# A change to a kernel

A Trainium2 kernel in raw Bass. Each change is traced through the code before it is run; then its result is given, and at the end why.

## The inputs

From the reference program:

~~~python
kernel_name = 'mk_lm_tower_d1_tok_ids768_r4_43e9fb'
~~~

The reference program's inputs, by name, type and shape:

~~~text
x: int32 [64, 128]
L0_tok_weight: float32 [50257, 192]
L0_attn_gate1: float32 []
L0_attn_in_proj_w: float32 [1030, 192]
L0_attn_conv_w: float32 [640, 4]
L0_attn_conv_b: float32 [640]
L0_attn_dt_bias: float32 [6]
L0_attn_A_log: float32 [6]
L0_attn_D: float32 [6]
L0_attn_norm_w: float32 [384]
L0_attn_out_proj_w: float32 [192, 384]
L0_ffn_Wsc: float32 [192, 4]
L0_ffn_bsc: float32 [4]
L0_ffn_W1c: float32 [4, 192, 768]
L0_ffn_b1c: float32 [4, 768]
L0_ffn_W2c: float32 [4, 768, 192]
L0_ffn_b2c: float32 [4, 192]
L0_ffn_Wsu: float32 [192, 4]
L0_ffn_bsu: float32 [4]
L0_ffn_W1u: float32 [4, 192, 768]
L0_ffn_b1u: float32 [4, 768]
L0_ffn_W2u: float32 [4, 768, 192]
L0_ffn_b2u: float32 [4, 192]
~~~

## The kernel

This version passes the check below. Parts that the changes do not touch are left out, as marked.

~~~python
from contextlib import ExitStack
import concourse.bass as bass
from concourse import mybir
F32 = mybir.dt.float32
I32 = mybir.dt.int32
BF16 = mybir.dt.bfloat16
ALU = mybir.AluOpType
ACT = mybir.ActivationFunctionType
AX = mybir.AxisListType
ds = bass.ds
P = 128
SEQS, L = 64, 128
NT = SEQS * L
D = 192
DB = D - P
GS = 4
NG = SEQS // GS
# ... lines 18 to 23 left out
F = 768
FC = F // P
FH = F // 2
NE = 4
CAP = NT // NE
LIST = NT
NLIST = NE * LIST + 2 * P
LINE = 16
DUMMY = NT
UT = 2
# ... lines 34 to 50 stand in the diff
LAST_SSD = NG + 1
KNOWN = 5
KNOWN_ROWS = GL * (2 * KNOWN - 1)
SW = 32
MAGIC = 12582912.0
QMAX, QEPS, LNEPS = 127.0, 1e-8, 1e-5
NO_SLOT = 40000.0
HPB = HEADS // 2
# ... lines 59 to 65 stand in the diff
def wait_apart(eng, sem, value, marks):
    if not (isinstance(value, int) and value <= 0):
        eng.wait_ge(sem, value)
        if not isinstance(value, int):
            eng.sem_inc(marks, 1)
class Chain:
    def __init__(self, eng, sem, turn, steps):
        self.eng, self.sem, self.base, self.steps, self.n = eng, sem, turn * steps, steps, 0
    def __call__(self, ins, marks=None):
        self.n += 1
        ins.then_inc(self.sem, 1)
        if marks is None:
# ... lines 78 to 83 stand in the diff
    if g is None or (g % 2 == 1 and g < NG - 1):
        return None
    return (g + 1) // 2, max(g - 1, 0) if g % 2 == 0 else g
def listed_turn(t):
    g = t - 5 if t <= LAST_SSD else t - 4
# ... lines 89 to 91 left out
def listed(p, n):
    groups = [1] + [2] * (NG // 2 - 1) + [1]
    return 16 * GS * sum(groups[p:n:2])
# ... lines 95 to 98 left out
def pipeline(body, turns=LAST_SSD + 1):
    for t in range(turns):
        body(t, *groups(t))
def build(nc, A, out):
    with ExitStack() as ctx:
        def sb(name, shape, dt=F32, c=ctx):
            return c.enter_context(nc.sbuf_tensor(name, shape, dt))
        def sem(name):
# ... lines 107 to 109 left out
        hr_dram = nc.dram_tensor("hr_dram", [NT + P, 2 * D], F32, kind="Internal").ap()
# ... lines 111 to 132 left out
        turn_of = [sb(f"turn_of{m}", [1, 2, 2 * TT[m] + 2], I32) for m in range(2)]
# ... lines 134 to 165 left out
        hx = sb("hx", [P, 4, GS, D], c=a)
# ... lines 167 to 178 left out
        hr = sb("hr", [P, 2, GS, 2 * D], c=a)
# ... lines 180 to 188 left out
        ids, ids_s = sb("ids", [P, 2, UT, LINE], I32), sb("ids_s", [P, 2, UT, LINE], I32)
        xg = sb("xg", [P, 2, UT, 2 * D])
        w1a_t, w1b_t = sb("w1a_t", [P, 2, F]), sb("w1b_t", [P, 2, FH])
        fx_a, fx_b = sb("fx_a", [P, TL]), sb("fx_b", [P, TL])
        ht = sb("ht", [P, 2, FC, TL])
        osb, res = sb("osb", [P, 2, UT, D]), sb("res", [P, 2, UT, D])
        og = sb("og", [P, 2, UT, D])
# ... lines 196 to 201 stand in the diff
        NC = NE * SEQS + NE
        cnt_a, cnt_b, ones_b, lt_b = (sb(n, [P, w], BF16) for n, w in (("cnt_a", NC), ("cnt_b", NC), ("ones_b", P), ("lt_b", P)))
        w1a_u = sb("w1a_u", [P, NE * F])
        w1b_u = sb("w1b_u", [P, NE * FH])
        w2s_u = sb("w2s_u", [P, NE * FC * D])
        b1s_u, b2s_u = sb("b1s_u", [P, NE * FC]), sb("b2s_u", [P, NE * D])
        tp, mm0, mm1, sg0, sg1, cx, yb, misc = (bank(n) for n in ("tp", "mm0", "mm1", "sg0", "sg1", "cx", "yb", "misc"))
# ... lines 209 to 211 left out
        hid, outp = ((mm0, mm1), (sg0, sg1)), (cx, yb)
        PFC, OUTC = 0, 128
        s_ids, s_wa, s_wc, s_wu, s_fill = sem("token_ids"), sem("weights_a"), sem("weights_c"), sem("weights_u"), sem("lists_filled")
        s_clear = sem("fill_values")
        s_const, s_prep, s_pe_, s_sig = sem("constants"), sem("prepared"), sem("exp_a_log"), sem("exp_gate")
        s_idx, s_q, s_rd = sem("gather_index"), sem("quant_scale"), sem("rounded")
        s_gath = [sem(f"gathered{p}") for p in range(2)]
        s_vr = sem("var1_s")
        s_ve, s_rstd, s_rs1, s_xn, s_hx = sem("stats1"), sem("rstd1_s"), sem("norm1_s"), sem("xn_s"), sem("hx_s")
        s_tr1, s_xt = sem("transposed1"), sem("xt_s")
        s_mm, s_ci, s_cv, s_xbc, s_z = sem("projected"), sem("conv_started"), sem("conv_done"), sem("xbc_s"), sem("z_s")
        s_zc = sem("z_copied")
        s_nr2 = sem("norm2_s")
        s_dab, s_u, s_dt = sem("dt_abs"), sem("dt_exp"), sem("dt_s")
        s_side, s_sdc, s_sdt = sem("side_products"), sem("side_copied"), sem("side_transposed")
        s_ct, s_rows, s_sg, s_e, s_cx, s_xd, s_m, s_yp, s_yd, s_y2 = (sem(n) for n in (
            "step_sums", "step_sum_rows", "seg_sums", "decays", "cb_and_x", "xd_s", "mixed", "y_product", "y_read", "y_gated"))
        s_sq, s_sd, s_rs, s_o, s_h1, s_ve2, s_rstd2, s_xn2 = (sem(n) for n in (
            "y_squared", "side_values", "rms", "out_product", "h1_s", "stats2", "rstd2_s", "xn2_s"))
        s_d, s_el, s_oh, s_pf, s_dest = (sem(n) for n in (
            "logits", "router_exp", "one_hot", "prefixes", "dest_s"))
        s_st = [sem(f"stored{p}") for p in range(2)]
        s_sc = [sem(f"listed{p}") for p in range(2)]
        c_pool = sem("pool_chain")
        ch = {n: sem(f"chain_{n}") for n in STEPS}
        s_cmp, s_cnt, s_tab, s_slot = sem("compared"), sem("counted"), sem("tiles_listed"), sem("slots_found")
        s_su = [sem(f"listed_u{p}") for p in range(2)]
        s_dts, s_free = sem("dt_values"), sem("stage_a_done")
        s_early = sem("early_units_listed")
        marks_dve, marks_pe, marks_pool, marks_act, marks_sp = (
            sem(f"marks_{n}") for n in ("dve", "pe", "pool", "act", "sp"))
        c_setup, c_find = sem("chain_setup"), sem("chain_lists")
        block = ctx.enter_context(nc.Block())
        hr_by_seq = hr_dram[0:NT, :].rearrange("(b l) c -> l b c", l=L)
        s_mean, s_wot, s_wots, s_fused, s_wy = (sem(n) for n in (
            "route_means", "w_out_transposed", "w_out_turned", "route_fused", "route_weights"))
        s_xw, s_lg = sem("route_from_x"), sem("route_values")
        n_wa = 16 * 21
        n_w = 16 * (2 + 4 * NE)
        f_w, f_t, f_x, f_m1, f_ge, f_m2, f_r, f_o = (sem(n) for n in (
            "unit_weights", "unit_transposed", "unit_x", "unit_hidden_product", "unit_gelu", "tile_out_product",
            "unit_rest", "tile_out"))
        f_id, f_is, f_g, f_og, f_s = ([sem(f"{n}{v}") for v in range(2)] for n in (
# ... lines 255 to 257 left out
        def turn(m, i, turn_, body):
            for v in range(2):
                body(m, i, v, turn_)
        def turns(eng, m, start, before, body):
            n = turn_count(eng, m)
            with eng.Fori(start, TT[m]) as i:
                with eng.If(i < n):
                    turn(m, i, i if m == 0 else i + before, body)
            return n
        def unit_back(m, i, v, before, lag):
            if lag == 1 and v == 1:
                return m, i, 0
            if m == 1 and isinstance(i, int) and i == 0:
                m, i = 0, before
            return m, i - 1, (v - lag) % 2
        def load_biases(eng, to, names, done):
            for dst_, name in zip(to, names):
                eng.dma_start(dst_[:, :], A[name]).then_inc(done, 16)
        def load_expert(eng, e, to, names, done):
            w1a_, w1b_, w2_ = to
            w1, w2 = (A[n] for n in names)
            eng.dma_start(w1a_[:, ds(e * F, F)], w1[ds(e, 1), 0:P, :].rearrange("e p f -> p (e f)")).then_inc(done, 16)
            for n in range(2):
                eng.dma_start(w1b_[n * DB:(n + 1) * DB, ds(e * FH, FH)],
                              w1[ds(e, 1), P:D, n * FH:(n + 1) * FH].rearrange("e p f -> p (e f)")).then_inc(done, 16)
            eng.dma_start(w2_[:, ds(e * FC * D, FC * D)].rearrange("p (c n) -> p c n", c=FC),
                          w2[ds(e, 1), :, :].rearrange("e (c p) n -> p (e c) n", p=P)).then_inc(done, 16)
        def experts_sp(sp, store):
            def lists_ready(m):
# ... lines 287 to 291 left out
                else:
                    for p in range(2):
                        sp.wait_ge(s_su[p], 16 * (LIST_V[p] * LIST_T + (1 - p) * (SEQS - sum(LIST_V) * LIST_T)))
            def load_ids(to, m, i, v, done):
                row = sp.value_load(turn_of[m][0:1, 0, ds(2 * i + v, 1)], min_val=0, max_val=NLIST - TL)
                rows = (list_c, list_u)[m][ds(row, TL), :].rearrange("(p t) o -> p t o", t=UT)
                sp.dma_start(to[:, v, :, :], rows).then_inc(done, 16)
            before = [0]
            def body(m, i, v, turn_):
                wait_apart(sp, f_g[v], 16 * UT * turn_, marks_sp)
                load_ids(ids, m, i, v, f_id[v])
                if not (isinstance(turn_, int) and turn_ < 1):
                    wait_apart(sp, f_s[v], 16 * UT * (turn_ - 1), marks_sp)
                    bm, bi, bv = unit_back(m, i, v, before[0], 2)
# ... lines 306 to 323 left out
            for v in range(2):
                wait_apart(sp, f_s[v], 16 * UT * (before[0] + n - 1), marks_sp)
# ... lines 326 to 366 left out
        def _(pool):
            chain = [0]
            def link(ins):
                chain[0] += 1
                ins.then_inc(c_pool, 1)
                pool.wait_ge(c_pool, chain[0])
# ... lines 373 to 413 left out
            def body(t, g1, g2, g3, g4, g5):
# ... lines 415 to 438 left out
                def route_y():
                    if g4 is None:
                        return
                    to = lgt[:, (g4 + 1) % RING, :, :]
# ... lines 443 to 446 left out
                def route():
                    if g4 is None:
                        return
                    to = lgt[:, (g4 + 1) % RING, :, :]
# ... lines 451 to 463 left out
                def list_tokens(part=None):
# ... lines 465 to 467 left out
                    b, first = of
# ... lines 469 to 472 left out
                    for j in range(n) if part is None else range(part * n // 2, (part + 1) * n // 2):
                        nc.gpsimd.indirect_dma_start(
                            out=list_c[:, :], out_offset=bass.IndirectOffsetOnAxis(ap=desti[:, p, j:j + 1], axis=0),
                            in_=tok[:, GS * first + j, :], in_offset=None).then_inc(s_sc[p], 16)
# ... lines 477 to 499 left out
                route_x()
                route_y()
                gate_y(2)
                norm2()
                list_tokens(1)
# ... lines 505 to 517 stand in the diff
                wait_apart(pool, f_id[v], 16 * (turn_ + 1), marks_pool)
                if m == 0 or isinstance(i, int):
                    wait_apart(pool, f_r, unit - 1, marks_pool)
                wait_apart(pool, f_t, unit - 1, marks_pool)
                rows = hr_dram[0:KNOWN_ROWS, :] if isinstance(unit, int) and unit < EARLY else hr_dram[:, :]
                for t in range(UT):
# ... lines 524 to 526 left out
            def gather_out(v, turn_):
                wait_apart(pool, f_is[v], 16 * (turn_ + 1), marks_pool)
                wait_apart(pool, f_r, 2 * turn_ + v - 1, marks_pool)
                for t in range(UT):
# ... lines 531 to 534 left out
            def scatter_unit(v, turn_):
                wait_apart(pool, f_is[v], 16 * (turn_ + 1), marks_pool)
                for t in range(UT):
                    wait_apart(pool, f_o, UT * (2 * turn_ + v) + t + 1, marks_pool)
                    nc.gpsimd.indirect_dma_start(
                        out=out_rows, out_offset=bass.IndirectOffsetOnAxis(ap=ids_s[:, v, t, 0:1], axis=0),
                        in_=osb[:, v, t, :], in_offset=None, bounds_check=NT - 1, oob_is_err=False).then_inc(f_s[v], 16)
            def common_landed():
                for v in range(2):
                    wait_apart(pool, f_s[v], 16 * UT * before[0], marks_pool)
            def unit_body(m, i, v, turn_):
                gather_unit(m, i, v, turn_)
                back = turn_ - 2 + v
                if not (isinstance(back, int) and back < 0):
# ... lines 549 to 555 stand in the diff
            nc.gpsimd.memset(zrow[:, :], 0.0)
            norm1(0)
            nc.gpsimd.memset(fill[:, :], DUMMY).then_inc(s_clear, 1)
            pool.wait_ge(s_clear, 1)
            pipeline(body)
            rms, route_y, norm2, list_tokens = body(NG + 2, *groups(NG + 2))
            rms()
            route_y()
            unit_body(0, 1, 0, 1)
# ... lines 565 to 569 left out
            unit_body(0, 2, 0, 2)
            list_tokens()
            unit_body(0, 2, 1, 2)
            turn(0, 3, 3, unit_body)
            for p in range(2):
                wait_apart(pool, s_st[p], CREDIT + 16 * (NG // 2), marks_pool)
            with pool.Fori(4, LISTING) as i:
# ... lines 577 to 583 stand in the diff
            before[0] = turns(pool, 0, LISTING + LIST_T, 0, unit_body)
            pool.wait_ge(s_tab, 2)
            turn(1, 0, before[0], unit_body)
            n1 = turn_count(pool, 1)
            with pool.Fori(1, TT[1]) as i:
# ... lines 589 to 603 left out
            for v in range(2):
                wait_apart(pool, f_s[v], 16 * UT * n, marks_pool)
        @block.scalar
        def _(act):
# ... lines 608 to 616 left out
            def body(t, g1, g2, g3, g4, g5):
# ... lines 618 to 714 left out
                def exp_logits():
                    if batch(g5) is None:
                        return
                    b, first = batch(g5)
# ... lines 719 to 759 left out
            def copy_x(unit):
                act.wait_ge(f_t, unit + 1)
# ... lines 762 to 771 left out
            def gelus(m, i, v, unit):
                b1_ = (b1s, b1s_u)[m]
                e = act.value_load(turn_of[m][0:1, 1, ds(2 * i + v, 1)], min_val=0, max_val=NE - 1)
                for step, chunks in enumerate(((0, 1, 3, 4), (2, 5))):
                    wait_apart(act, f_m1, 2 * unit + step + 1, marks_act)
# ... lines 777 to 780 left out
                    last.then_inc(f_ge, 1)
            def unit_body(m, i, v, turn_):
                unit = 2 * turn_ + v
                if not (isinstance(unit, int) and unit < 1):
                    gelus(*unit_back(m, i, v, before[0], 1), unit - 1)
                copy_x(unit)
# ... lines 787 to 820 left out
        def _(pe):
            mmul = nc.tensor.matmul
# ... lines 823 to 825 left out
            mmul(misc[:, 0:2 * NE], ones[0:DB, :], wr_b[:, :], start=False, stop=True).then_inc(s_mean, 1)
# ... lines 827 to 832 left out
            for c in range(ZT):
                to = misc[:, OUTC + 2 * NE * c:OUTC + 2 * NE * (c + 1)]
# ... lines 835 to 837 left out
            def transpose_x(v, turn_):
                pe.wait_ge(f_g[v], 16 * UT * (turn_ + 1))
# ... lines 840 to 843 left out
            def body(t, g1, g2, g3, g4, g5):
# ... lines 845 to 856 left out
                def step_sums():
# ... lines 858 to 861 left out
                    mmul(sg1[:, HPB * P:(HPB + 1) * P], drep[:, :], le[:, :], start=True, stop=True).then_inc(s_ct, 1)
# ... lines 863 to 898 left out
                def side_back():
# ... lines 900 to 908 left out
                    nc.tensor.transpose(misc[:, 0:P], side_s[:, :], ident[:, :]).then_inc(s_sdt, 1)
                def project(m):
# ... lines 911 to 925 left out
                    if m % 2 == 1:
                        for n in range(2):
                            r, c0 = slice(n * DB, (n + 1) * DB), column(m - 1 + n)
                            mmul(tile_bank(g2, m - 1 + n)[:, :], win_b[r, c0:c0 + P], xt_b[r, p, :], start=False, stop=True).then_inc(s_mm, 1)
# ... lines 930 to 941 left out
                def to_tp(half):
                    if g1 is None:
                        return
                    rows, c0 = (P, DB)[half], half * P
# ... lines 946 to 956 left out
                def prefixes():
# ... lines 958 to 960 left out
                    b, first = of
# ... lines 962 to 1019 left out
                project(6)
                cbx(3)
                out_product(1)
                to_tp(1)
                step_sums()
                project(7)
# ... lines 1026 to 1048 stand in the diff
                    wait(pe, f_o, UT * (unit - 1) + t + 1)
# ... lines 1050 to 1081 stand in the diff
            pe.wait_ge(s_early, 1)
            pe.wait_ge(s_zc, ZT * NG)
            pe.wait_ge(s_e, GS * NG)
            hidden_product(0, 0, 0, nothing)
            side, side_back, out_product, prefixes = body(NG + 2, *groups(NG + 2))
            side()
            pe.wait_ge(s_sdc, NG + 2)
            transpose_x(1, 0)
            side_back()
            out_product(0)
            hidden_product(0, 1, 1, nothing)
# ... lines 1093 to 1121 stand in the diff
            ts, tt, stt = v.tensor_scalar, v.tensor_tensor, v.scalar_tensor_tensor
            n_setup = [0]
            def link(ins):
                n_setup[0] += 1
                ins.then_inc(c_setup, 1)
                dve.wait_ge(c_setup, n_setup[0])
# ... lines 1128 to 1135 left out
            def norm_stats(x, st, mv, minus, var, link):
                link(row_stats(x, st, mv, link))
                ts(var, mv[:, :, 1], LNEPS, None, ALU.add)
                return ts(minus, mv[:, :, 0], -1.0, None, ALU.mult)
            def quantise(g):
                p, link = g % 2, Chain(dve, ch["quant"], g, STEPS["quant"])
                dve.wait_ge(s_gath[p], 64 * (g // 2 + 1))
                link(v.tensor_reduce(q1[:, 0, :], gath[:, p, :, :], AX.X, ALU.max, apply_absolute_value=True))
                wait(dve, s_rs1, g)
                link(ts(q1[:, 1, :], q1[:, 0, :], 1.0 / QMAX, QEPS, ALU.mult, ALU.max))
                wait(dve, s_rd, g)
                v.reciprocal(q1[:, 2, :], q1[:, 1, :]).then_inc(s_q, 1)
                link.end()
            def clip(g):
                p, link = g % 2, Chain(dve, ch["clip"], g, STEPS["clip"])
# ... lines 1151 to 1163 left out
            ts(nega[:, :], nega[:, :], -1.0, None, ALU.mult).then_inc(s_prep, 1)
# ... lines 1165 to 1171 left out
            v.tensor_copy(ysq[0:DB, 1, 0:ZT * P], cx[0:DB, 0:ZT * P]).then_inc(s_wots, 1)
            v.memset(wy[:, :, :], 0.0)
            def body(t, g1, g2, g3, g4, g5):
# ... lines 1175 to 1183 left out
                def side_read():
# ... lines 1185 to 1191 left out
                    v.tensor_copy(sd[:, slot, :, :], misc[:, 0:P].rearrange("p (j r) -> p j r", j=GS)[:, :, 0:SIDE]).then_inc(s_sd, 1)
# ... lines 1193 to 1199 left out
                def softplus():
# ... lines 1201 to 1218 left out
                    for jj in range(2):
                        for rep in range(2):
                            to = drep[:, :].rearrange("p (q b r) -> p q b r", q=2, b=2)
# ... lines 1222 to 1227 left out
                def conv(m):
# ... lines 1229 to 1234 left out
                    for back in range(1, TAPS):
                        ins = stt(out=dst_[:, :, back:L], in0=src[:, :, 0:L - back],
# ... lines 1237 to 1240 left out
                    ins.then_inc(s_cv, 1)
# ... lines 1242 to 1280 left out
                def stats2():
# ... lines 1282 to 1285 left out
                    norm_stats(lambda j: hr[:, g4 % 2, j, 0:D], st2, mv2, minus2[:, :], var2[:, :],
                               chains["h1"]).then_inc(s_ve2, 1)
                    chains["h1"].end()
                def logits():
# ... lines 1290 to 1293 left out
                    at = (first5 + 1) % RING
# ... lines 1295 to 1300 left out
                def pick():
# ... lines 1302 to 1304 left out
                    at = slice(GS * first5, GS * (g5 + 1))
# ... lines 1306 to 1313 left out
                    v.tensor_reduce(more[:, :], oh[:, 0:n5, 0, :].rearrange("p j e -> p e j"), AX.X, ALU.add).then_inc(s_oh, 1)
# ... lines 1315 to 1319 left out
                def places():
# ... lines 1321 to 1323 left out
                    b, first = of
# ... lines 1325 to 1387 left out
                if t == 0:
                    dve.wait_ge(s_fused, 1)
                    v.tensor_copy(wy[:, :, R8:R8 + 2 * NE],
                                  misc[:, OUTC:OUTC + ZT * 2 * NE].rearrange("p (c e) -> p c e", c=ZT)).then_inc(s_wy, 1)
# ... lines 1392 to 1395 left out
            def step_on(ins):
                nf[0] += 1
                ins.then_inc(c_find, 1)
                dve.wait_ge(c_find, nf[0])
            def turn_table(m, counts):
                if m == 1:
                    step_on(tt(lst[:, 0, :], counts, base_e[:, :], ALU.subtract))
                step_on(ts(lst[:, 1, :], lst[:, 0, :], float(TL - 1), 1.0 / TL, ALU.add, ALU.mult))
                step_on(ts(lst[:, 1, :], lst[:, 1, :], 0.5 - 0.5 / TL, MAGIC, ALU.subtract, ALU.add))
                step_on(ts(lst[:, 1, :], lst[:, 1, :], MAGIC, None, ALU.subtract))
                if m == 0:
                    step_on(tt(lst[:, 1, :], lst[:, 1, :], taken[:, :], ALU.subtract))
                    step_on(ts(lst[:, 2, 0:1], lst[:, 1, 0:1], float(EARLY), None, ALU.add))
                else:
                    step_on(ts(lst[:, 1, 0:1], lst[:, 1, 0:1], 1.0, None, ALU.max))
                    step_on(v.tensor_copy(lst[:, 2, 0:1], lst[:, 1, 0:1]))
                for e in range(1, NE):
                    step_on(tt(lst[:, 2, e:e + 1], lst[:, 2, e - 1:e], lst[:, 1, e:e + 1], ALU.add))
                step_on(ts(lst[:, 3, :], lst[:, 1, :], -float(TL), float(LIST), ALU.mult, ALU.add))
                at = slice(EARLY if m == 0 else 0, 2 * TT[m] + 2)
                r = trow[:, :, at]
                if m == 0:
                    step_on(tt(start_c[:, 0:NE - 1], taken[:, 1:NE], taken[:, 0:NE - 1], ALU.subtract))
                    step_on(stt(out=lst[:, 3, 0:NE - 1], in0=start_c[:, 0:NE - 1], scalar=float(TL), in1=lst[:, 3, 0:NE - 1],
                                op0=ALU.mult, op1=ALU.add))
                    step_on(ts(start_c[:, NE - 1:NE], taken[:, 0:1], -float(EARLY), float(TL), ALU.add, ALU.mult))
                    step_on(ts(r[:, 1, :], r[:, 0, :], float(TL), start_c[:, NE - 1:NE], ALU.mult, ALU.add))
                else:
                    step_on(ts(r[:, 1, :], r[:, 0, :], float(TL), None, ALU.mult))
                step_on(v.memset(r[:, 2, :], 0.0))
                for e in range(NE - 1):
                    step_on(ts(r[:, 3, :], r[:, 0, :], lst[:, 2, e:e + 1], None, ALU.is_ge))
                    tt(r[:, 2, :], r[:, 2, :], r[:, 3, :], ALU.add)
                    step_on(stt(out=r[:, 1, :], in0=r[:, 3, :], scalar=lst[:, 3, e:e + 1], in1=r[:, 1, :],
                             op0=ALU.mult, op1=ALU.add))
                v.tensor_copy(turn_of[m][:, 0, at], r[:, 1, :])
                v.tensor_copy(turn_of[m][:, 1, at], r[:, 2, :])
                step_on(ts(lst[:, 0, 0:1], lst[:, 2, NE - 1:NE], 1.0, 0.5, ALU.add, ALU.mult))
                step_on(ts(lst[:, 0, 0:1], lst[:, 0, 0:1], 0.25, MAGIC, ALU.subtract, ALU.add))
                ts(turns_n[m][:, :], lst[:, 0, 0:1], MAGIC, float(LEAST[m]), ALU.subtract, ALU.subtract).then_inc(s_tab, 1)
            def early_units():
# ... lines 1437 to 1439 left out
                step_on(ts(early[:, 1, :], early[:, 1, :], 0.5 - 0.5 / TL, MAGIC, ALU.subtract, ALU.add))
                step_on(ts(early[:, 1, :], early[:, 1, :], MAGIC, None, ALU.subtract))
# ... lines 1442 to 1444 left out
                step_on(ts(early[:, 3, :], early[:, 1, :], -float(TL), float(LIST), ALU.mult, ALU.add))
                r = trow[:, :, 0:EARLY]
                step_on(ts(r[:, 1, :], r[:, 0, :], float(TL), None, ALU.mult))
                step_on(v.memset(r[:, 2, :], 0.0))
                for e in range(NE - 1):
                    step_on(ts(r[:, 3, :], r[:, 0, :], early[:, 2, e:e + 1], None, ALU.is_ge))
                    tt(r[:, 2, :], r[:, 2, :], r[:, 3, :], ALU.add)
                    step_on(stt(out=r[:, 1, :], in0=r[:, 3, :], scalar=early[:, 3, e:e + 1], in1=r[:, 1, :],
                                op0=ALU.mult, op1=ALU.add))
                v.tensor_copy(turn_of[0][:, 0, 0:EARLY], r[:, 1, :])
                v.tensor_copy(turn_of[0][:, 1, 0:EARLY], r[:, 2, :]).then_inc(s_early, 1)
                step_on(ts(early[:, 4, :], early[:, 2, :], float(EARLY), None, ALU.min))
# ... lines 1457 to 1459 left out
            def unit_weights(m, i, v, unit):
                w1a_, w1b_ = ((w1a, w1b), (w1a_u, w1b_u))[m]
                e = dve.value_load(turn_of[m][0:1, 1, ds(2 * i + v, 1)], min_val=0, max_val=NE - 1)
                wait(dve, f_m1, 2 * (unit - 1))
                v_ = nc.vector
                v_.tensor_copy(w1a_t[:, v, :], w1a_[:, ds(e * F, F)])
                v_.tensor_copy(w1b_t[:, v, :], w1b_[:, ds(e * FH, FH)]).then_inc(f_w, 1)
            by_e = lambda t_: t_[:, :, :].rearrange("p b e -> p e b")
            confb = conf[:, :].unsqueeze(1).broadcast_to([P, NE, SEQS])
# ... lines 1469 to 1502 stand in the diff
                step_on(ts(tmp[:, :, :], tmp[:, :, :], -1.0, 1.0, ALU.mult, ALU.add))
                step_on(tt(tmp[:, :, :], tmp[:, :, :], by_e(ohc), ALU.mult))
                step_on(v.tensor_reduce(drop[:, :], tmp[:, :, :].rearrange("p e b -> p b e"), AX.X, ALU.add))
                step_on(tt(cmp_[:, :, :], by_e(ohu), drop[:, :].unsqueeze(1).broadcast_to([P, NE, SEQS]), ALU.mult))
                for e in range(NE):
                    last = v.tensor_tensor_scan(out=scn[:, e, :], data0=cmp_[:, e, :], data1=zero[:, :],
                                                initial=float(e * LIST // P), op0=ALU.add, op1=ALU.add)
                step_on(last)
                v.tensor_copy(cnt_a[:, NE * SEQS:NC], scn[:, :, SEQS - 1])
# ... lines 1512 to 1524 stand in the diff
                    dve.wait_ge(f_g[v], 16 * UT * (turn_ + 1))
                else:
                    dve.wait_ge(f_og[v], 16 * UT * (i + 1))
# ... lines 1528 to 1558 stand in the diff
                if first:
                    wait_apart(dve, f_w, unit + 1, marks_dve)
                    unit_weights(m, i, v, unit)
                finish_tiles(v, turn_ - 1)
                unit_weights(m, i if v == 0 else i + 1, 1 - v, unit + 1)
                if not first:
                    rest(m, i - 1 + v, 1 - v, turn_ - 1 + v)
            pipeline(body)
            unit_weights(0, 0, 1, 1)
            rest(0, 0, 0, 0)
# ... lines 1569 to 1571 left out
            rest(0, 0, 1, 0)
# ... lines 1573 to 1576 left out
            unit_weights(0, 1, 0, 2)
            finish_tiles(0, 0)
            places()
            rest(0, 1, 0, 1)
            unit_weights(0, 1, 1, 3)
# ... lines 1582 to 1584 left out
            finish_tiles(1, 0)
            rest(0, 1, 1, 1)
            unit_weights(0, FIRST, 0, 4)
            places()
            dve.wait_ge(s_dest, CREDIT + BATCHES)
            dve.sem_inc(s_free, 1)
            v.memset(cnt_a[:, :], 0.0)
            v.memset(cnt_b[:, :], 0.0)
            v.memset(ones_b[:, :], 1.0)
# ... lines 1594 to 1618 stand in the diff
            n = turns(dve, 1, 1, before[0], unique)
            finish_tiles(0, before[0] + n - 1)
            rest(1, n - 1, 1, before[0] + n - 1)
            finish_tiles(1, before[0] + n - 1)
_INS = ["x_t", "table", "w_in", "conv_w", "conv_b", "a_log", "d_skip", "norm_w", "gate", "w_out",
        "w_route", "w_dt", "w_sq", "side_c", "b_route", "seg_c", "w4", "iota", "base_e", "w1c", "w2c", "b1c", "b2c", "w1u", "w2u", "b1u", "b2u"]
def kernel(x, L0_tok_weight, L0_attn_gate1, L0_attn_in_proj_w, L0_attn_conv_w, L0_attn_conv_b, L0_attn_dt_bias,
# ... lines 1626 to 1634 left out
    def columns(*parts):
# ... lines 1636 to 1643 left out
    def by_part(b):
        return np.asarray(b).reshape(NE * FC, P).T
# ... lines 1646 to 1677 left out
~~~

## The check

Each version is built for the chip and then run in the instruction-level simulator with its race detector on. The run must end, and the outputs must be finite and agree with the reference within bounds. A version can fail by a data race, a semaphore race, a deadlock, NaN or inf, wrong values, a read of memory that it has not written, or a refusal by the build. The simulator fills memory that was never written with NaN and refuses most reads of bytes that still belong to an earlier tile. The race detector takes semaphore waits and drains, with what follows from them, as order. Queue order serves between TensorE's matmuls and transposes, except in the row-tile case below; on another engine it does not order a compute instruction's write after an earlier compute instruction's read, whatever the distance. It also counts as data races, when nothing orders them, two engines on one PSUM bank and 32-partition quadrant, reads included; two matmuls from different row tiles of one tiling mode into one bank and quadrant; and two Pool instructions in which different Q7 cores both read or both write the same 16 partitions, the cores being counted from each operand's start partition. A wait on an engine's compute instruction covers its earlier compute instructions. Most reads of SBUF or PSUM bytes last written under another tensor's name are refused, padding included.

## Change 1, to the kernel above

~~~diff
--- before.py
+++ after.py
@@ -34,17 +34,18 @@
 TL = UT * P
 TT = tuple((n // TL + NE + 1) // 2 for n in (NT, NT - CAP))
 LEAST = (NT // (2 * TL), 1)
-BITS = 28
+LEAST_KEY = 0.125
+BITS = 26
 R8, MSR, DTR = 0, 2 * NE, 2 * NE + 1
 XR = DTR + HEADS
 RING = 8
-RANKS = 4
-PER = 3
-SEARCH = BITS // (2 * PER)
+RANKS = 2
+PER = 4
 EARLY = 8
 FIRST = 2
-LISTING = FIRST + SEARCH + 2
-LIST_V = (4, 4)
+SEARCHED = FIRST + 5
+LISTING = SEARCHED
+LIST_V = (4, 3)
 LIST_T = SEQS // sum(LIST_V)
 CREDIT = 1
 BATCHES = NG // 2 + 1
@@ -59,7 +60,7 @@
 SIDE = XR + 2 * NE
 SERIES = (2.0, 0.666663159, 0.400248537, 0.279614188, 0.281746573)
 ROWS = 32
-STEPS = dict(norm=5, quant=2, clip=3, tap=10, soft=9, ssd=4, h1=2, pick1=1, pick2=6, place=2, find=6, route=4)
+STEPS = dict(norm=5, quant=2, clip=3, tap=10, soft=9, ssd=4, h1=2, pick1=1, pick2=6, place=2, find=9, route=4)
 def wait(eng, sem, value):
     if not (isinstance(value, int) and value <= 0):
         eng.wait_ge(sem, value)
@@ -78,6 +79,11 @@
             self.eng.wait_ge(self.sem, self.base + self.n)
         else:
             wait_apart(self.eng, self.sem, self.base + self.n, marks)
+    def go(self, ins):
+        self.n += 1
+        ins.then_inc(self.sem, 1)
+    def join(self, to=None):
+        self.eng.wait_ge(self.sem, self.base + (self.n if to is None else to))
     def end(self):
         assert self.n == self.steps, (self.n, self.steps)
 def batch(g):
@@ -196,6 +202,8 @@
         key, cmp_, eqk = sb("key", [P, NE, SEQS]), sb("cmp_", [P, NE, SEQS]), sb("eqk", [P, NE, SEQS])
         scn, tmp = sb("scn", [P, NE, SEQS]), sb("tmp", [P, NE, SEQS])
         thr, cand, tot, step, need = (sb(n, [P, NE]) for n in ("thr", "cand", "tot", "step", "need"))
+        base, won, lost, above_n = (sb(n, [P, NE]) for n in ("base", "won", "lost", "above_n"))
+        cnt_s = sb("cnt_s", [P, NE], BF16)
         zero = sb("zero", [P, SEQS])
         drop = sb("drop", [P, SEQS])
         slotf = sb("slotf", [P, SEQS])
@@ -505,13 +513,15 @@
                 gate_y(3)
                 if t + 1 < NG:
                     norm1(t + 1)
-            def list_dropped(i, p, n):
-                c0 = i * sum(LIST_V) + p * LIST_V[0]
-                for c in range(c0, c0 + n):
+            def list_columns(p, columns):
+                for c in columns:
                     nc.gpsimd.indirect_dma_start(
                         out=list_u[:, :], out_offset=bass.IndirectOffsetOnAxis(ap=slot_u[:, c:c + 1], axis=0),
                         in_=tok[:, c, :], in_offset=None,
                         bounds_check=NE * LIST - 1, oob_is_err=False).then_inc(s_su[p], 16)
+            def list_dropped(i, p):
+                c0 = i * sum(LIST_V) + p * LIST_V[0]
+                list_columns(p, range(c0, c0 + LIST_V[p]))
             before = [0]
             def gather_unit(m, i, v, turn_):
                 unit = 2 * turn_ + v
@@ -549,7 +559,7 @@
                     scatter_unit(1 - v, back)
             def listing(m, i, v, turn_):
                 unit_body(m, i, v, turn_)
-                list_dropped(i - LISTING, v, LIST_V[v])
+                list_dropped(i - LISTING, v)
             for g in range(2):
                 gather(g)
             nc.gpsimd.iota(tok[:, :, :], pattern=[[L, SEQS], [0, LINE]], base=0, channel_multiplier=1)
@@ -577,7 +587,8 @@
                 turn(0, i, i, unit_body)
             unit_body(0, LISTING, 0, LISTING)
             wait_apart(pool, s_slot, 1, marks_pool)
-            list_dropped(0, 0, LIST_V[0])
+            list_dropped(0, 0)
+            list_columns(0, range(LIST_T * sum(LIST_V), SEQS))
             listing(0, LISTING, 1, LISTING)
             for i in range(LISTING + 1, LISTING + LIST_T):
                 turn(0, i, i, listing)
@@ -1026,23 +1037,32 @@
                 y(3)
             pipeline(body)
             before = [0]
+            def expert_of(m, i, v):
+                return pe.value_load(turn_of[m][0:1, 1, ds(2 * i + v, 1)], min_val=0, max_val=NE - 1)
             def hidden_product(m, v, unit, between):
+                def whole(c, first):
+                    for n in range(2):
+                        last = mmul(hid[n][c // 2][:, c % 2 * TL:(c % 2 + 1) * TL], w1a_t[:, v, (3 * n + c) * P:(3 * n + c + 1) * P],
+                                    fx_a[:, :], start=first, stop=not first)
+                    return last
+                def halves(c, first):
+                    for n in range(2):
+                        r = slice(n * DB, (n + 1) * DB)
+                        last = mmul(hid[n][c // 2][:, c % 2 * TL:(c % 2 + 1) * TL], w1b_t[r, v, c * P:(c + 1) * P],
+                                    fx_b[r, :], start=first, stop=not first)
+                    return last
                 pe.wait_ge(f_w, unit + 1 + m)
                 pe.wait_ge(f_x, unit + 1)
-                for step, cs in enumerate(((0, 1), (2,))):
-                    wait(pe, f_ge, 2 * unit - 1 + step)
-                    for c in cs:
-                        o = [hid[n][c // 2][:, c % 2 * TL:(c % 2 + 1) * TL] for n in range(2)]
-                        for n in range(2):
-                            mmul(o[n], w1a_t[:, v, (3 * n + c) * P:(3 * n + c + 1) * P], fx_a[:, :], start=True, stop=False)
-                        for n in range(2):
-                            r = slice(n * DB, (n + 1) * DB)
-                            last = mmul(o[n], w1b_t[r, v, c * P:(c + 1) * P], fx_b[r, :], start=False, stop=True)
-                    last.then_inc(f_m1, 1)
-                    if step == 0:
-                        between()
-            def unit_out(m, i, v, unit, between):
-                e = pe.value_load(turn_of[m][0:1, 1, ds(2 * i + v, 1)], min_val=0, max_val=NE - 1)
+                wait(pe, f_ge, 2 * unit - 1)
+                whole(0, True)
+                halves(0, False)
+                halves(1, True)
+                between()
+                whole(1, False).then_inc(f_m1, 1)
+                wait(pe, f_ge, 2 * unit)
+                whole(2, True)
+                halves(2, False).then_inc(f_m1, 1)
+            def unit_out(m, e, v, unit, between):
                 w2_ = (w2s, w2s_u)[m]
                 pe.wait_ge(f_ge, 2 * unit + 2)
                 for t in range(UT):
@@ -1050,32 +1070,40 @@
                     for k in range(FC):
                         last = mmul(outp[t][:, 0:D], ht[:, v, k, t * P:(t + 1) * P],
                                     w2_[:, ds(e * (FC * D) + k * D, D)], start=(k == 0), stop=(k == FC - 1))
-                        if t == 0 and k == FC // 2 - 1:
-                            between()
                     last.then_inc(f_m2, 1)
+                    if t == 0:
+                        between()
             def count(n):
                 pe.wait_ge(s_cmp, n + 1)
-                mmul(misc[:, 0:NC], ones_b[:, :], cnt_a[:, :], start=True, stop=False)
-                mmul(misc[:, 0:NC], lt_b[:, :], cnt_b[:, :], start=False, stop=True).then_inc(s_cnt, 1)
-            def unit_body(m, i, v, turn_, counts=(None, None, None)):
+                if n < BITS:
+                    mmul(misc[:, 0:NE], ones_b[:, :], cnt_s[:, :], start=True, stop=True).then_inc(s_cnt, 1)
+                else:
+                    mmul(misc[:, 0:NC], ones_b[:, :], cnt_a[:, :], start=True, stop=False)
+                    mmul(misc[:, 0:NC], lt_b[:, :], cnt_b[:, :], start=False, stop=True).then_inc(s_cnt, 1)
+            def unit_body(m, i, v, turn_, counts=(None,) * PER):
                 unit = 2 * turn_ + v
                 def counted(n):
                     return lambda: None if counts[n] is None else count(counts[n])
+                out = not (isinstance(unit, int) and unit < 2)
+                if out:
+                    om, oi, ov = unit_back(m, i, v, before[0], 2)
+                    e = expert_of(om, oi, ov)
                 if not (isinstance(unit, int) and unit < 1):
                     bm, bi, bv = unit_back(m, i, v, before[0], 1)
                     hidden_product(bm, bv, unit - 1, counted(0))
                 transpose_x(v, turn_)
-                if not (isinstance(unit, int) and unit < 2):
-                    bm, bi, bv = unit_back(m, i, v, before[0], 2)
-                    unit_out(bm, bi, bv, unit - 2, counted(1))
-                else:
-                    counted(1)()
-                counted(2)()
+                counted(1)()
+                if out:
+                    unit_out(om, e, ov, unit - 2, counted(2))
+                counted(3)()
             def searching(m, i, v, turn_):
-                first = PER * (2 * i + v - 1 - 2 * FIRST)
-                unit_body(m, i, v, turn_, [None if isinstance(n, int) and not 0 <= n < BITS + RANKS else n
-                                      for n in range(first, first + PER)] if isinstance(first, int)
-                     else [first + n for n in range(PER)])
+                at = 2 * (i - FIRST) + v - 1
+                counts = [n if 0 <= n < BITS else None for n in range(PER * at, PER * (at + 1))]
+                if at == BITS // PER:
+                    counts[PER - 1] = BITS
+                if at == BITS // PER + 1:
+                    counts[PER - 2] = BITS + 1
+                unit_body(m, i, v, turn_, counts)
             def nothing():
                 pass
             pe.wait_ge(s_wc, n_w)
@@ -1093,29 +1121,29 @@
             out_product(1)
             pe.wait_ge(s_xd, GS * NG)
             pe.wait_ge(s_yd, GS * NG)
-            unit_out(0, 0, 0, 0, nothing)
+            unit_out(0, expert_of(0, 0, 0), 0, 0, nothing)
             prefixes()
             transpose_x(0, 1)
             hidden_product(0, 0, 2, nothing)
             _, _, _, prefixes = body(NG + 3, *groups(NG + 3))
             transpose_x(1, 1)
-            unit_out(0, 0, 1, 1, nothing)
+            unit_out(0, expert_of(0, 0, 1), 1, 1, nothing)
             prefixes()
             turn(0, FIRST, FIRST, searching)
             turn(0, FIRST + 1, FIRST + 1, searching)
             pe.wait_ge(s_tab, 1)
-            with pe.Fori(FIRST + 2, FIRST + SEARCH + 1) as i:
+            for i in range(FIRST + 2, SEARCHED):
                 turn(0, i, i, searching)
-            turn(0, FIRST + SEARCH + 1, FIRST + SEARCH + 1, searching)
-            before[0] = turns(pe, 0, FIRST + SEARCH + 2, 0, unit_body)
+            before[0] = turns(pe, 0, SEARCHED, 0, unit_body)
             pe.wait_ge(s_tab, 2)
             pe.wait_ge(s_wu, n_w)
             turn(1, 0, before[0], unit_body)
             n = turns(pe, 1, 1, before[0], unit_body)
             end = 2 * (before[0] + n)
-            hidden_product(1, 1, end - 1, lambda: None)
+            experts = [expert_of(1, n - 1, v) for v in range(2)]
+            hidden_product(1, 1, end - 1, nothing)
             for v in range(2):
-                unit_out(1, n - 1, v, end - 2 + v, lambda: None)
+                unit_out(1, experts[v], v, end - 2 + v, nothing)
         @block.vector
         def _(dve):
             v = nc.vector
@@ -1469,34 +1497,51 @@
             eb = lambda t_: t_[:, :].unsqueeze(2).broadcast_to([P, NE, SEQS])
             cnt = lambda t_: t_[:, 0:NE * SEQS].rearrange("p (e b) -> p e b", e=NE)
             counts = cnt(misc)
+            def row_counts():
+                with nc.allow_low_precision(reason="whole numbers up to 64"):
+                    return v.tensor_reduce(cnt_s[:, :], cmp_[:, :, :], AX.X, ALU.add)
+            def tested(link):
+                link.go(stt(out=won[:, :], in0=misc[:, 0:NE], scalar=float(CAP), in1=cand[:, :], op0=ALU.is_ge, op1=ALU.mult))
+            def failed(link):
+                link.go(stt(out=lost[:, :], in0=misc[:, 0:NE], scalar=float(CAP), in1=misc[:, 0:NE], op0=ALU.is_lt, op1=ALU.mult))
             def search(t):
                 link = Chain(dve, ch["find"], t, STEPS["find"])
                 dve.wait_ge(s_cnt, t + 1)
-                link(v.tensor_reduce(tot[:, :], counts, AX.X, ALU.add))
-                link(ts(tot[:, :], tot[:, :], float(CAP), None, ALU.is_ge))
-                link(tt(tot[:, :], tot[:, :], step[:, :], ALU.mult))
-                link(tt(thr[:, :], thr[:, :], tot[:, :], ALU.add))
-                link(ts(step[:, :], step[:, :], 0.5, None, ALU.mult))
-                link(tt(cand[:, :], thr[:, :], step[:, :], ALU.add))
+                link.go(stt(out=tot[:, :], in0=misc[:, 0:NE], scalar=float(CAP), in1=step[:, :], op0=ALU.is_ge, op1=ALU.mult))
+                tested(link)
+                link.join(1)
+                link.go(tt(cand[:, :], tot[:, :], base[:, :], ALU.add))
+                failed(link)
+                link.join(3)
+                link.go(tt(cmp_[:, :, :], key[:, :, :], eb(cand), ALU.is_ge))
+                link.go(tt(thr[:, :], thr[:, :], won[:, :], ALU.max))
+                link.join(5)
+                row_counts().then_inc(s_cmp, 1)
+                link.go(ts(step[:, :], step[:, :], 0.5, None, ALU.mult))
+                link.go(tt(above_n[:, :], above_n[:, :], lost[:, :], ALU.max))
+                link.join(7)
+                link.go(stt(out=base[:, :], in0=step[:, :], scalar=0.5, in1=thr[:, :], op0=ALU.mult, op1=ALU.add))
                 link.end()
-                tt(cnt(cnt_a), key[:, :, :], eb(cand), ALU.is_ge).then_inc(s_cmp, 1)
-            def above():
-                dve.wait_ge(s_cnt, BITS + 1)
+            def threshold():
+                link = Chain(dve, ch["find"], BITS - 1, STEPS["find"])
+                dve.wait_ge(s_cnt, BITS)
+                tested(link)
+                failed(link)
+                link.join()
+                link.go(tt(thr[:, :], thr[:, :], won[:, :], ALU.max))
+                link.go(tt(above_n[:, :], above_n[:, :], lost[:, :], ALU.max))
+                link.join()
                 tt(cmp_[:, :, :], key[:, :, :], eb(thr), ALU.is_gt)
                 step_on(tt(eqk[:, :, :], key[:, :, :], eb(thr), ALU.is_equal))
-                v.tensor_copy(cnt(cnt_a), cmp_[:, :, :]).then_inc(s_cmp, 1)
-            def at_threshold():
-                dve.wait_ge(s_cnt, BITS + 2)
-                step_on(v.tensor_reduce(tot[:, :], counts, AX.X, ALU.add))
-                step_on(ts(need[:, :], tot[:, :], -1.0, float(CAP), ALU.mult, ALU.add))
+                ts(need[:, :], above_n[:, :], -1.0, float(CAP), ALU.mult, ALU.add)
+                v.tensor_copy(cnt(cnt_b), eqk[:, :, :])
                 for e in range(NE):
                     last = v.tensor_tensor_scan(out=scn[:, e, :], data0=eqk[:, e, :], data1=zero[:, :], initial=0.0,
                                                 op0=ALU.add, op1=ALU.add)
                 step_on(last)
-                v.tensor_copy(cnt(cnt_b), eqk[:, :, :])
                 tt(cnt(cnt_a), scn[:, :, :], eqk[:, :, :], ALU.subtract).then_inc(s_cmp, 1)
             def dropped():
-                dve.wait_ge(s_cnt, BITS + 3)
+                dve.wait_ge(s_cnt, BITS + 1)
                 step_on(tt(tmp[:, :, :], counts, eb(need), ALU.is_lt))
                 step_on(tt(tmp[:, :, :], tmp[:, :, :], eqk[:, :, :], ALU.mult))
                 step_on(tt(tmp[:, :, :], tmp[:, :, :], cmp_[:, :, :], ALU.add))
@@ -1512,13 +1557,12 @@
                 v.tensor_copy(cnt(cnt_b), cmp_[:, :, :])
                 tt(cnt(cnt_a), scn[:, :, :], cmp_[:, :, :], ALU.subtract).then_inc(s_cmp, 1)
             def slots():
-                dve.wait_ge(s_cnt, BITS + 4)
+                dve.wait_ge(s_cnt, BITS + RANKS)
                 step_on(tt(tmp[:, :, :], counts, cmp_[:, :, :], ALU.mult))
                 step_on(v.tensor_reduce(slotf[:, :], tmp[:, :, :].rearrange("p e b -> p b e"), AX.X, ALU.add))
                 step_on(ts(drop[:, :], drop[:, :], -NO_SLOT, NO_SLOT, ALU.mult, ALU.add))
                 step_on(tt(slotf[:, :], slotf[:, :], drop[:, :], ALU.add))
                 v.tensor_copy(slot_u[:, :], slotf[:, :]).then_inc(s_slot, 1)
-                turn_table(1, misc[0:1, NE * SEQS:NC])
             def rest(m, i, v, turn_):
                 e = dve.value_load(turn_of[m][0:1, 1, ds(2 * i + v, 1)], min_val=0, max_val=NE - 1)
                 if m == 0:
@@ -1528,31 +1572,54 @@
                 wait_apart(dve, f_o, UT * (2 * turn_ + v - 1), marks_dve)
                 tt(res[:, v, :, :], xg[:, v, :, 0:D] if m == 0 else og[:, v, :, :],
                    (b2s, b2s_u)[m][:, ds(e * D, D)].unsqueeze(1).broadcast_to([P, UT, D]), ALU.add).then_inc(f_r, 1)
+            def finish_tile(v, turn_, t):
+                unit = 2 * turn_ + v
+                if t == 0:
+                    wait(dve, f_s[v], 16 * UT * turn_)
+                    dve.wait_ge(f_r, unit + 1)
+                dve.wait_ge(f_m2, UT * unit + t + 1)
+                tt(osb[:, v, t, :], outp[t][:, 0:D], res[:, v, t, :], ALU.add).then_inc(f_o, 1)
             def finish_tiles(v, turn_):
-                unit = 2 * turn_ + v
-                wait(dve, f_s[v], 16 * UT * turn_)
-                dve.wait_ge(f_r, unit + 1)
                 for t in range(UT):
-                    dve.wait_ge(f_m2, UT * unit + t + 1)
-                    tt(osb[:, v, t, :], outp[t][:, 0:D], res[:, v, t, :], ALU.add).then_inc(f_o, 1)
-            def search_step(n):
-                if not isinstance(n, int) or n < BITS:
-                    search(n)
-                elif n < BITS + RANKS:
-                    (above, at_threshold, dropped, slots)[n - BITS]()
-            def common(m, i, v, turn_, first=None):
-                unit = 2 * turn_ + v
-                if not (isinstance(unit, int) and unit < 2):
-                    finish_tiles(v, turn_ - 1)
-                if first is not None:
-                    search_step(first - 1)
-                    search_step(first)
-                unit_weights(m, i if v == 0 else i + 1, 1 - v, unit + 1)
+                    finish_tile(v, turn_, t)
+            def common(m, i, v, turn_):
+                finish_tiles(v, turn_ - 1)
+                unit_weights(m, i if v == 0 else i + 1, 1 - v, 2 * turn_ + v + 1)
                 rest(m, i, v, turn_)
-                if first is not None:
-                    search_step(first + 1)
-            def searching(m, i, v, turn_):
-                common(m, i, v, turn_, PER * (2 * i + v - 2 * FIRST))
+            def rest_before(i, v):
+                rest(0, i - 1 + v, 1 - v, i - 1 + v)
+            def weights_after(i, v):
+                unit_weights(0, i + v, 1 - v, 2 * i + v + 1)
+            def searching(i, v):
+                first = PER * (2 * (i - FIRST) + v - 1)
+                search(first)
+                if first > 0:
+                    rest_before(i, v)
+                search(first + 1)
+                weights_after(i, v)
+                search(first + 2)
+                finish_tile(v, i - 1, 0)
+                search(first + 3)
+                finish_tile(v, i - 1, 1)
+            def found(i, v):
+                search(BITS - 2)
+                rest_before(i, v)
+                threshold()
+                weights_after(i, v)
+                finish_tiles(v, i - 1)
+            def ranked(i, v):
+                rest_before(i, v)
+                dropped()
+                weights_after(i, v)
+                finish_tile(v, i - 1, 0)
+                slots()
+                finish_tile(v, i - 1, 1)
+            def tabled(i, v):
+                rest_before(i, v)
+                weights_after(i, v)
+                turn_table(1, misc[0:1, NE * SEQS:NC])
+                finish_tiles(v, i - 1)
+                rest(0, i, v, i)
             def unique(m, i, v, turn_):
                 unit = 2 * turn_ + v
                 first = v == 0 and isinstance(i, int)
@@ -1594,25 +1661,29 @@
             v.tensor_copy(lt_b[:, :], lt[:, :])
             v.memset(zero[:, :], 0.0)
             v.memset(og[:, :, :, :], 0.0)
-            step_on(v.memset(step[:, :], 1.0))
-            step_on(v.memset(thr[:, :], 0.0))
+            v.memset(step[:, :], 0.5)
+            v.memset(thr[:, :], LEAST_KEY)
+            v.memset(above_n[:, :], 0.0)
+            v.memset(cand[:, :], LEAST_KEY + 0.5)
+            v.memset(base[:, :], LEAST_KEY + 0.25)
             step_on(tt(key[:, :, :], by_e(ohc), confb, ALU.mult))
             step_on(stt(out=key[:, :, :], in0=by_e(ohc), scalar=1.0, in1=key[:, :, :], op0=ALU.subtract, op1=ALU.add))
-            step_on(tt(cand[:, :], thr[:, :], step[:, :], ALU.add))
-            tt(cnt(cnt_a), key[:, :, :], eb(cand), ALU.is_ge).then_inc(s_cmp, 1)
+            step_on(tt(cmp_[:, :, :], key[:, :, :], eb(cand), ALU.is_ge))
+            row_counts().then_inc(s_cmp, 1)
             finish_tiles(0, 1)
             unit_weights(0, FIRST, 1, 5)
             rest(0, FIRST, 0, FIRST)
             turn_table(0, None)
             dve.wait_ge(s_tab, 1)
-            search_step(0)
-            search_step(1)
-            searching(0, FIRST, 1, FIRST)
-            with dve.Fori(FIRST + 1, FIRST + SEARCH) as i:
-                turn(0, i, i, searching)
-            turn(0, FIRST + SEARCH, FIRST + SEARCH, searching)
-            turn(0, FIRST + SEARCH + 1, FIRST + SEARCH + 1, searching)
-            before[0] = turns(dve, 0, FIRST + SEARCH + 2, 0, common)
+            searching(FIRST, 1)
+            for i in range(FIRST + 1, FIRST + 3):
+                for v_ in range(2):
+                    searching(i, v_)
+            searching(FIRST + 3, 0)
+            found(FIRST + 3, 1)
+            ranked(FIRST + 4, 0)
+            tabled(FIRST + 4, 1)
+            before[0] = turns(dve, 0, SEARCHED, 0, common)
             dve.wait_ge(s_tab, 2)
             dve.wait_ge(s_wu, n_w)
             turn(1, 0, before[0], unique)
~~~

### Trace

1. Hunks in order.
- Constants: BITS 26, RANKS 2, PER 4, SEARCHED = LISTING = 7, LIST_V (4,3), LIST_T = 64//7 = 9, LEAST_KEY 0.125.
- STEPS: find=9.
- Chain: `go` increments without a wait; `join` waits for the base plus a given count.
- SBUF: base, won, lost, above_n (fp32 [P,4]) and cnt_s (bf16 [P,4]).
- Pool: `list_dropped` split, with one more call for the leftover column.
- PE: hidden_product reordered in mm0, mm1, sg0, sg1; expert load moved earlier; `between` moved after tile 0; `count` uses misc[:,0:4] for n < 26; four counts per unit; the searching loop is static.
- DVE: search rewritten; threshold replaces above and at_threshold; dropped and slots wait on new values; finish_tile split; new unit bodies; new initial memsets.

2. Listing. Columns covered are 9*7 = 63, and `range(LIST_T * sum(LIST_V), SEQS)` adds column 63 on p=0. Increments on s_su[0] are 16*(36+1), and SP waits 16*(4*9+(64-63)), the same number. On s_su[1], 16*27 matches. LISTING + LIST_T = 16 = LEAST[0], so the static turns end where they may. This closes.

3. PSUM groups in hidden_product. `whole(0, True)` starts mm0/sg0 columns 0:256 and `halves(0, False)` ends them. `halves(1, True)` then clears the bank's bits, but group 0 is complete. `whole(1, False)` adds to columns 256:512, whose bits halves(1) set. Within halves, n=0 writes the mm banks from rows 0:64 and n=1 the sg banks from rows 64:128, so two row tiles never share a bank. f_m1 still rises by two per unit, and the waits `2 * unit - 1` and `2 * unit` on f_ge precede the same banks. Closed.

4. PE counts against DVE searches. (2,1): at=0, counts 0..3. (3,0): 4..7. (4,0): 12..15. (5,0): 20..23. (5,1): at=6 gives 24, 25, None, then 26 in the last place. (6,0): at=7 puts 27 in place 2. DVE runs searches 0..3 at (2,1), up to 23 at (5,0), then search(24), and threshold waits s_cnt 26. dropped waits 27 and slots waits 28. All counts match.

5. Can these block each other? At (2,1) PE runs hidden_product for unit 4, with f_w at least 5 from earlier. Count 0 waits s_cmp 1, from the initial row_counts. Count 1 follows search(0). unit_out of unit 3 needs f_o 5 for tile 0, given by finish_tiles(0,1), which brings f_o to 6. Count 2 comes after tile 0, count 3 after tile 1. DVE does search(2), then finish_tile tile 0 on f_m2 = 7, then search(3), then tile 1. The weights of unit 6 wait f_m1 10, given inside hidden_product of unit 4. At (3,0) the gather of unit 6 needs f_r 5, met by `rest(0, FIRST, 0, FIRST)`. At (6,0) and (6,1), rests for units 11, 12 and 13 are all issued. No cycle appears.

6. Initial values for search. `step_on(tt(key...))` waits after the memsets, so step, thr, above_n, cand and base are written and complete. won, lost and tot are written before use. cnt_s is written by row_counts under `allow_low_precision`; whole numbers to 64 are exact in bf16.

7. Arithmetic. Steps run 2^-1 to 2^-26 from 0.125. Next cand is thr + (passed ? step : 0) + step/2, which is tot + base. Rounding above 0.25 can repeat a candidate or skip to the next representable value; each test uses the stored cand, and thr takes only passing ones through max. An expert with too few keys keeps thr 0.125, and above_n becomes its total. The arithmetic holds.

8. Operand legality in `failed`: `in0=misc[:, 0:NE]` and `in1=misc[:, 0:NE]` are two PSUM tensor inputs. The Trainium skill's PSUM page says a VectorE instruction may take one, and that a second reads as zeros without an error. On the chip lost would then be 0, above_n 0 and need = CAP. Every tie at thr would be kept, which differs only when more keys tie than fit. Whether the build refuses this operand pair is not shown. This is a real defect of uncertain effect in the check.

9. Ordering in search, with n numbering the increments:
 - 1: tot reads misc, step.
 - 2: `tested` writes won and reads cand (`in1=cand[:, :]`).
 - `link.join(1)`.
 - 3: `link.go(tt(cand[:, :], tot[:, :], base[:, :], ALU.add))` writes cand.
 - 4: lost; join(3).
 - 5: cmp_; 6: thr; join(5); row_counts; 7: step; 8: above_n; join(7); 9: base.
 
 Does anything hold write 3 until read 2 is done? The only wait between them is join(1), which reaches base+1 when instruction 1 completes. It covers the earlier ones, not instruction 2. Instruction 2 has no other wait behind it before 3. For t=0: the sem reaches 1 after tot, 2 after won; DVE waits for 1, then writes cand [P,4] while won may still be reading the same bytes. For t=12 the base is 108, the wait is for 109, and the read completes at 110. For t=24: wait 217, read 218. The race check does not take DVE queue order for a write after an earlier read, so this pair is unordered in every search.

10. The other pairs in search. Base (9 of the previous turn) is read by 3, covered by join(1). won is written by 2 after its reader 6, covered by join(7). lost is rewritten by 4 after 8, covered by join(1). cmp_ is rewritten after row_counts, ordered through s_cmp and s_cnt. thr is rewritten by 6 after reader 9 of the previous turn, covered by join(1). step is rewritten by 7 after reader 1, under join(5). base is rewritten by 9 after reader 3. misc is rewritten by PE after row_counts, which follows 1, 2 and 4. Within `search`, only cand is open.

11. Threshold: tested and failed write different buffers, then a full join; max, then a full join. cmp_, eqk, need and cnt_b come before later waits. Within `threshold` these close.

12. Weighing. The unordered read and write of cand in search is certain by the race rule and is met at search(0). The double PSUM operand ranks second: a refusal by the build would come earlier, but no printed line shows one, and its numerical effect needs ties. The forecast is a data race on cand between the `won` instruction and the next `cand` write.

Verdict before the run: it fails with a data race (chance of passing: 14 in 100).

### Result

The version was refused by the build.

~~~text
AssertionError: scalar_tensor_tensor: in0 and in1 cannot both be in PSUM; an instruction reads at most one non-scalar input from PSUM (copy one to SBUF first)
  line 1678, in _: searching(FIRST, 1)
  line 1595, in searching: search(first)
  line 1514, in search: failed(link)
  line 1506, in failed: link.go(stt(out=lost[:, :], in0=misc[:, 0:NE], scalar=float(CAP), in1=misc[:, 0:NE], op0=ALU.is_lt, op1=ALU.mult))
~~~

## Trying a fix

Step 8 found it: `failed` names `misc[:, 0:NE]` as both `in0` and `in1`, the pair that the message refuses in `scalar_tensor_tensor`. The counts need an SBUF copy; `need` is free until `threshold` sets it. Step 9's open pair on `cand` is closed by the same join.

~~~diff
--- before.py
+++ after.py
@@ -61,5 +61,5 @@
 SERIES = (2.0, 0.666663159, 0.400248537, 0.279614188, 0.281746573)
 ROWS = 32
-STEPS = dict(norm=5, quant=2, clip=3, tap=10, soft=9, ssd=4, h1=2, pick1=1, pick2=6, place=2, find=9, route=4)
+STEPS = dict(norm=5, quant=2, clip=3, tap=10, soft=9, ssd=4, h1=2, pick1=1, pick2=6, place=2, find=10, route=4)
 def wait(eng, sem, value):
     if not (isinstance(value, int) and value <= 0):
@@ -1503,6 +1503,7 @@
             def tested(link):
                 link.go(stt(out=won[:, :], in0=misc[:, 0:NE], scalar=float(CAP), in1=cand[:, :], op0=ALU.is_ge, op1=ALU.mult))
+                link.go(v.tensor_copy(need[:, :], misc[:, 0:NE]))
             def failed(link):
-                link.go(stt(out=lost[:, :], in0=misc[:, 0:NE], scalar=float(CAP), in1=misc[:, 0:NE], op0=ALU.is_lt, op1=ALU.mult))
+                link.go(stt(out=lost[:, :], in0=need[:, :], scalar=float(CAP), in1=need[:, :], op0=ALU.is_lt, op1=ALU.mult))
             def search(t):
                 link = Chain(dve, ch["find"], t, STEPS["find"])
@@ -1510,15 +1511,15 @@
                 link.go(stt(out=tot[:, :], in0=misc[:, 0:NE], scalar=float(CAP), in1=step[:, :], op0=ALU.is_ge, op1=ALU.mult))
                 tested(link)
-                link.join(1)
+                link.join(3)
                 link.go(tt(cand[:, :], tot[:, :], base[:, :], ALU.add))
                 failed(link)
-                link.join(3)
+                link.join(4)
                 link.go(tt(cmp_[:, :, :], key[:, :, :], eb(cand), ALU.is_ge))
                 link.go(tt(thr[:, :], thr[:, :], won[:, :], ALU.max))
-                link.join(5)
+                link.join(6)
                 row_counts().then_inc(s_cmp, 1)
                 link.go(ts(step[:, :], step[:, :], 0.5, None, ALU.mult))
                 link.go(tt(above_n[:, :], above_n[:, :], lost[:, :], ALU.max))
-                link.join(7)
+                link.join(8)
                 link.go(stt(out=base[:, :], in0=step[:, :], scalar=0.5, in1=thr[:, :], op0=ALU.mult, op1=ALU.add))
                 link.end()
@@ -1527,4 +1528,5 @@
                 dve.wait_ge(s_cnt, BITS)
                 tested(link)
+                link.join()
                 failed(link)
                 link.join()
~~~

Each `scalar_tensor_tensor` now reads at most one PSUM tensor. The join on 3 completes the copy before `failed` and the `cand` read before its rewrite; later joins move up by one and `find=10` matches ten increments. `need` is overwritten only after its readers are joined, and no SBUF is added. The new numbering is a small risk; faults that the refusal hid, in the reordered PE and DVE units or in left-out lines, are the larger one. Chance of passing: 77 in 100.

The patched version passed the check.

The run confirms that the build accepts the pair in SBUF and that the patched version passes the whole check; it was not run on a chip. The patch cures both faults, but no run tested `join(3)` alone. It orders slightly more than it must: the `cand` write also waits for the copy to `need`, which it does not read. `link.join(2)` there and `link.join(3)` before `failed` would also serve.

## Why change 1 failed

A VectorE instruction may take at most one non-scalar input from PSUM, and naming the same bytes twice makes no exception. The limit stands in the Trainium skill's PSUM page and is asserted by the build. Before the change, the search read the counts through a `tensor_reduce` with one PSUM input into `tot`, and went on in SBUF.

The second fault rests on another rule, that of the check: its race detector does not take DVE queue order as ordering a write after an earlier read. Before the change each `link(...)` waited for its own instruction.

The trace in hindsight. Step 8 quoted the deciding line and the one-PSUM-input limit, and it was right that no printed line showed a refusal. Step 12 went wrong in the weighing: it noted that a refusal would come earlier, yet ranked the operand pair second and forecast a data race, which this version never reached. The check lists a refusal by the build among the ways to fail, so the certain breach of an operand rule should have led the forecast.

Step 9's race is a second fault that the printed code supports. The refused version never ran, so no run reported it, and the patched version closes it along with the first. The recounted numbers of steps 2, 4 and 9 hold.

To carry over. When a change adds a two-input VectorE instruction, look up the memory of `in0` and `in1`: two non-scalar PSUM inputs are refused, even when both name the same bytes. Rank such an operand breach above any race, since the build is met first.
